# A change to a kernel

A Trainium2 kernel in Tile for eight cores. Each change is traced through the code before it is run; then its result is given, and at the end why.

## The inputs

From the reference program:

~~~python
kernel_name = 'mk_adj_ffn_d1_adj_r2_4bbfe2'
~~~

The reference program's inputs, by name, type and shape, before any split over the cores:

~~~text
x: bfloat16 [16, 512, 128]
adj: bfloat16 [16, 512, 512]
L0_gnn_gamma: bfloat16 [128]
L0_gnn_beta: bfloat16 [128]
L0_gnn_W_self: bfloat16 [128, 128]
L0_gnn_W_neigh: bfloat16 [128, 128]
L0_ffn_Wg: bfloat16 [128, 8]
L0_ffn_bg: bfloat16 [8]
L0_ffn_bias: bfloat16 [8]
L0_ffn_W1: bfloat16 [8, 128, 256]
L0_ffn_b1: bfloat16 [8, 256]
L0_ffn_W2: bfloat16 [8, 256, 128]
L0_ffn_b2: bfloat16 [8, 128]
~~~

## The kernel

This version passes the check below.

~~~python
import re
import concourse.bass as bass
import concourse.tile as tile
from concourse import mybir
from concourse.libnrt import PhysicalAddress, get_dma_mask_from_physical, logical_to_physical_core_id
from concourse.masks import make_identity
BF = mybir.dt.bfloat16
F32 = mybir.dt.float32
AF = mybir.ActivationFunctionType
OP = mybir.AluOpType
AX = mybir.AxisListType
ET = mybir.EngineType
P = 128
NB = 2
NE = 8
EPS = 1e-5
DVE_T = (21, 30)
PIECES = (((0, 4),), ((0, 2), (2, 4)))
HALF = {"h0": (0, 2), "h1": (2, 4), "h": (0, 4)}
ORDER = """
    warm9 st0 row00:V sta0 row01:V xh02:V dp0 row02:A row03:V xh01:V so10 si10 so20 xh03:V xh00:V si20 so30 tp0
    warm1 D0:V aff0:A si30 st1 at01 at03 ae01 at02 dp1 ae03 at00 row11:V ae02 z0 warm3 so11 row12:V sta1 zs0:V
    ae00 xh13:G row13:A xh11:V pre0h0 xh12:V gbias row10:V xh10:G so21 b1p si11 abs0h0 pre0h1 so31 si21 D1:V
    exp0h0 tp1 abs0h1 si31 q0h0 at12 ln0h0 at10 aff1:V exp0h1 at13 ae12 x20h0 z1 q0h1 ln0h1 at11 warm4 zs1:V ae10
    ae11 x20h1 ls0h0 ae13 b1t pre1h bp ls0h1 la0h0 ap0h0 la0h1 b2p warm1 abs1h ap0h1 b2f exp1h q1h b2a t20 warm2
    xe0 ln1h up4 lg0 up11 ev4:A g10 up1 ev11:A up14 x21h gx0 ev1:A up2 warm1 g20 ev2:A up7 ls1h ev7:A t30 warm2
    ev14:A up15 cT0:V la1h up0 ev15:A d00 ap1h up6 ev0:A up3 ev6:A up12 t21 ev3:A up5 xe1 sc0:V sc1:G up13 ev5:A
    dn0 sc3:V lg1 sc2:V ev12:A dn3 sc5:G sc4:V dn1 ev13:A dn2 g11 up27 up25 ev27:A sc6:G up23 sc7:V dn5 sc11:V gx1
    dn4 ev25:A g21 up18 sc13:G dn11 ev23:A dn6 sc12:V up31 ev18:A t31 sc15:V sc14:G dn12 cT1:V ev31:A up24 up10
    ev24:A dn7 up8 ev10:A dn14 up19 dn13 ev8:A sc10:V up9 dn15 ev19:A sc8:V dn10 up21 ev9:A up20 dn8 sc19:V sc18:G
    ev20:A d01 sc9:V up26 ev21:V dn9 ev26:A sc20:G dn19 res0 dn18 dn21 sc25:V up22 up16 sc26:V ev22:A dn20 sc23:V
    dn26 ev16:A sc24:V up17 sc22:G dn23 sc27:V ev17:A dn24 sc31:V up29 sc16:V up30 ev29:A sc17:G dn22 ev30:V dn31
    up28 dn25 sc29:V ev28:A dn27 dn30 dn16 sc28:V dn17 dn28 dn29 res1
"""
def input_shard_spec():
    ax = ("core_a", "core_b", "hbm")
    return {"x": (ax, None, None), "adj": (ax, None, None)}
def kernel(tc, ins, outs):
    nc = tc.nc
    pid = nc.sync.partition_id()
    with (
        tc.sbuf_pool(name="const", bufs=1) as cp,
        tc.psum_pool(name="pz", bufs=3) as pz,
        tc.psum_pool(name="pm", bufs=1) as pm,
        tc.psum_pool(name="py", bufs=2) as py,
    ):
        every = cp.tile([P, 8, NB, 4, 128], BF, name="every")
        sems = sum(len(p) for p in PIECES)
        with tc.collective(replica_groups=[list(range(8))], shared_outs=[every[:]], sems=sems) as cc:
            with tc.manual_schedule(engines={ET.PE, ET.Activation, ET.DVE, ET.Pool}):
                Kernel(tc, ins, outs[0], pid, cp, pz, pm, py, every, cc).run()
class Kernel:
    def __init__(self, tc, ins, out, pid, cp, pz, pm, py, every, cc):
        self.tc, self.nc, self.ins, self.out, self.pid = tc, tc.nc, ins, out, pid
        self.cp, self.pz, self.pm, self.py, self.every, self.cc = cp, pz, pm, py, every, cc
        self.t = [dict() for _ in range(NB)]
        self.zt, self.downs = {}, [0] * NB
    def run(self):
        self.load()
        eng = {"V": self.nc.vector, "A": self.nc.scalar, "G": self.nc.gpsimd}
        for tok in ORDER.split():
            name, _, e = tok.partition(":")
            e = eng.get(e)
            key, num, half = re.fullmatch(r"(so1|so2|so3|si1|si2|si3|x2|t2|t3|g1|g2|b1p|b1t|b2p|b2f|b2a|d0|[A-Za-z]+)(\d*)(h\d?)?", name).groups()
            fn = getattr(self, "o_" + key)
            if key in ("up", "ev", "sc", "sp", "dn", "warm"):
                args = [int(num)]
            else:
                args = [int(ch) for ch in num]
            if half:
                args += HALF[half]
            fn(*args, **({"eng": e} if e is not None else {}))
    def sb(self, b, name, shape, dt=F32):
        if name not in self.t[b]:
            self.t[b][name] = self.cp.tile(shape, dt, name=f"{name}{b}")
        return self.t[b][name]
    def ps(self, b, name, shape, dt=F32, tag=None):
        if name not in self.t[b]:
            self.t[b][name] = self.pm.tile(shape, dt, name=f"{name}{b}", tag=tag or f"m{b}")
        return self.t[b][name]
    def load(self):
        nc, cp, ins = self.nc, self.cp, self.ins
        nc.scalar.preload_act_table_set("natural_log_exp_and_others")
        xv = [ins["x"][b].rearrange("(p c) f -> p c f", c=4) for b in range(NB)]
        av = [ins["adj"][b].rearrange("(p c) j -> p c j", c=4) for b in range(NB)]
        for b in range(NB):
            self.sb(b, "x", [P, 4, 128], BF)
            self.sb(b, "adj", [P, 4, 512], BF)
        gam = cp.tile([P, 1], BF, name="gam")
        bet = cp.tile([P, 1], BF, name="bet")
        self.wsn = wsn = cp.tile([P, 2, 128], BF, name="wsn")
        self.wg = wg = cp.tile([P, NE], BF, name="wg")
        self.bgb = bgb = cp.tile([P, 2, NE], BF, name="bgb")
        self.w1 = w1 = cp.tile([P, NE, 256], BF, name="w1")
        self.w2 = w2 = cp.tile([P, NE, 2, 128], BF, name="w2")
        self.b1r = b1r = cp.tile([NE, 256], BF, name="b1r")
        self.b2r = b2r = cp.tile([NE, 128], BF, name="b2r")
        x, adj = [self.t[b]["x"] for b in range(NB)], [self.t[b]["adj"] for b in range(NB)]
        with self.tc.manual_schedule(engines={ET.SP}):
            nc.sync.dma_start(out=x[0][:], in_=xv[0])
            nc.sync.dma_start(out=adj[0][:, 0:2, :], in_=av[0][:, 0:2, :])
            nc.sync.dma_start(out=adj[0][:, 2:4, :], in_=av[0][:, 2:4, :])
            nc.sync.dma_start(out=wsn[:, 1, :], in_=ins["L0_gnn_W_neigh"][:, :])
            nc.sync.dma_start(out=wsn[:, 0, :], in_=ins["L0_gnn_W_self"][:, :])
            nc.sync.dma_start(out=x[1][:], in_=xv[1])
            nc.sync.dma_start(out=adj[1][:], in_=av[1])
            nc.sync.dma_start(out=w1[:], in_=ins["L0_ffn_W1"][:].rearrange("e d h -> d e h"))
            nc.sync.dma_start(out=w2[:], in_=ins["L0_ffn_W2"][:].rearrange("e (p k) d -> p e k d", k=2))
        self.ident = ident = cp.tile([P, P], BF, name="ident")
        self.ones = cp.tile([P, 1], BF, name="ones")
        self.zero = cp.tile([P, 512], BF, name="zero")
        nc.vector.memset(self.zero[:], 0.0)
        nc.vector.memset(self.ones[:], 1.0)
        nc.gpsimd.dma_start(out=gam[:], in_=ins["L0_gnn_gamma"][:].rearrange("(p o) -> p o", o=1))
        nc.gpsimd.dma_start(out=bet[:], in_=ins["L0_gnn_beta"][:].rearrange("(p o) -> p o", o=1))
        make_identity(nc, ident[:])
        nc.gpsimd.dma_start(out=b1r[:], in_=ins["L0_ffn_b1"][:, :])
        nc.gpsimd.dma_start(out=b2r[:], in_=ins["L0_ffn_b2"][:, :])
        nc.gpsimd.dma_start(out=wg[:], in_=ins["L0_ffn_Wg"][:, :])
        nc.gpsimd.dma_start(out=bgb[:, 0, :], in_=ins["L0_ffn_bg"][:].partition_broadcast(P))
        nc.gpsimd.dma_start(out=bgb[:, 1, :], in_=ins["L0_ffn_bias"][:].partition_broadcast(P))
        self.gb32 = cp.tile([P, 2], F32, name="gb32")
        nc.gpsimd.tensor_copy(self.gb32[:, 0:1], gam[:])
        nc.gpsimd.tensor_copy(self.gb32[:, 1:2], bet[:])
        for b in range(NB):
            nc.gpsimd.memset(self.sb(b, "cT", [P, 512], BF)[:], 0.0)
        self.wcat = cp.tile([P, 128], BF, name="wcat")
        nc.gpsimd.tensor_add(self.wcat[:], wsn[:, 0, :], wsn[:, 1, :])
        self.gbias = cp.tile([P, NE], F32, name="gbias")
        self.res = cp.tile([P, NB, 4, 128], BF, name="res")
        self.dummy = self.py.tile([P, 512], F32, name="dummy", tag="y")
    def o_gbias(self):
        self.nc.gpsimd.tensor_add(self.gbias[:], self.bgb[:, 0, :], self.bgb[:, 1, :])
    def o_warm(self, n):
        for _ in range(n):
            self.nc.tensor.matmul(self.dummy[:], self.zero[:, :128], self.zero[:], start=True, stop=True)
    def o_b1p(self):
        b1v = self.b1r[:].rearrange("e (p k) -> e p k", k=2)
        self.b1p = self.pm.tile([P, 2, NE], BF, name="b1p", tag="s")
        for k in range(2):
            self.nc.tensor.transpose(self.b1p[:, k, :], b1v[:, :, k], self.ident[:NE, :NE])
    def o_b1t(self):
        self.b1t = self.cp.tile([P, 2, NE], F32, name="b1t")
        self.nc.scalar.copy(self.b1t[:], self.b1p[:])
    @staticmethod
    def folded(b):
        return [(g % 16 // 2, g % 2) for g in DVE_T if g // 16 == b]
    def o_bp(self):
        nc, cp = self.nc, self.cp
        self.nb1t = cp.tile([P, 2, NE], F32, name="nb1t")
        nc.gpsimd.tensor_scalar(self.nb1t[:], self.b1t[:], -1.0, None, op0=OP.mult)
        self.b2e, self.b1d = [], []
        for b in range(NB):
            b2e = cp.tile([P, 128], BF, name=f"b2e{b}")
            nc.gpsimd.memset(b2e[:], 0.0)
            self.b2e.append(b2e)
            b1d = cp.tile([P, 2, NE, NE], BF, name=f"b1d{b}")
            self.b1d.append(b1d)
            if self.folded(b):
                nc.gpsimd.memset(b1d[:], 0.0)
            else:
                nc.gpsimd.tensor_copy(b2e[:NE, :], self.b2r[:])
            for e, k in self.folded(b):
                nc.gpsimd.tensor_copy(b1d[:, k, e, e : e + 1], self.b1t[:, k, e : e + 1])
    def o_b2p(self):
        self.b2p = {}
        for b in range(NB):
            tiles = self.folded(b)
            if tiles:
                self.b2p[b] = self.pm.tile([NE, 128], F32, name="b2p", tag="s")
            for n, (e, k) in enumerate(tiles):
                self.nc.tensor.matmul(
                    self.b2p[b][:], self.b1d[b][:, k, e, :], self.w2[:, e, k, :], start=(n == 0), stop=(n == len(tiles) - 1)
                )
    def o_b2f(self):
        self.b2f = {}
        for b, p in self.b2p.items():
            self.b2f[b] = self.cp.tile([NE, 128], F32, name=f"b2f{b}")
            self.nc.scalar.copy(self.b2f[b][:], p[:])
    def o_b2a(self):
        for b, f in self.b2f.items():
            self.nc.gpsimd.tensor_tensor(self.b2e[b][:NE, :], f[:], self.b2r[:], op=OP.add)
    def o_st(self, b):
        nc, x = self.nc, self.t[b]["x"]
        bs, mv, vv = self.sb(b, "bs", [P, 4, 6]), self.sb(b, "mv", [P, 4, 2]), self.sb(b, "vv", [P, 4])
        for c in range(4):
            nc.vector.bn_stats(bs[:, c, :], x[:, c, :])
        for c in range(4):
            nc.vector.bn_aggr(mv[:, c, :], bs[:, c, :])
        nc.vector.tensor_scalar(vv[:], mv[:, :, 1], 1.0 + EPS, EPS * EPS, op0=OP.mult, op1=OP.add)
    def o_sta(self, b):
        vv, rs = self.t[b]["vv"], self.sb(b, "rs", [P, 4])
        self.nc.scalar.activation(vv[:], vv[:], AF.Ln)
        self.nc.scalar.activation(rs[:], vv[:], AF.Exp, scale=-0.5)
    def o_dp(self, b):
        av = self.t[b]["adj"][:].rearrange("p c (q k) -> p c k q", k=4)
        dp = self.ps(b, "dp", [P, 4], tag="s")
        for k in range(4):
            for c in range(4):
                self.nc.tensor.matmul(dp[:, k : k + 1], av[:, c, k, :], self.ones[:], start=(c == 0), stop=(c == 3))
    def o_row(self, b, c, eng):
        adj, din, junk = self.t[b]["adj"][:, c, :], self.sb(b, "din", [P, 4])[:, c : c + 1], self.sb(b, "junk", [P, 4, 512], BF)
        if eng is self.nc.scalar:
            eng.activation(junk[:, c, :], adj, AF.Copy, accum_out=din)
        else:
            eng.tensor_scalar(junk[:, c, :], adj, 1.0, 0.0, op0=OP.mult, op1=OP.add, accum_out=din)
    def inv1(self, b, d, name, sign):
        s, m = self.sb(b, name, [P, 4]), self.sb(b, name + "m", [P, 4])
        self.nc.vector.tensor_scalar(s[:], d[:], 1e-18, None, op0=OP.max)
        self.nc.vector.tensor_scalar(m[:], d[:], 0.0, sign, op0=OP.not_equal, op1=OP.mult)
    def inv2(self, b, name):
        s = self.t[b][name]
        self.nc.scalar.activation(s[:], s[:], AF.Ln)
        self.nc.scalar.activation(s[:], s[:], AF.Exp, scale=-0.5)
    def inv3(self, b, name):
        s, m = self.t[b][name], self.t[b][name + "m"]
        self.nc.vector.tensor_mul(s[:], s[:], m[:])
    def o_so1(self, b):
        self.inv1(b, self.t[b]["dp"], "so", -1.0)
    def o_so2(self, b):
        self.inv2(b, "so")
    def o_so3(self, b):
        self.inv3(b, "so")
    def o_si1(self, b):
        self.inv1(b, self.t[b]["din"], "si", 1.0)
    def o_si2(self, b):
        self.inv2(b, "si")
    def o_si3(self, b):
        self.inv3(b, "si")
    def o_D(self, b, eng):
        D = self.sb(b, "D", [P, 4, 128], BF)
        for c in range(4):
            s = self.t[b]["so"][:, c : c + 1]
            if eng is self.nc.scalar:
                eng.activation(D[:, c, :], self.ident[:], AF.Copy, scale=s)
            else:
                eng.tensor_scalar(D[:, c, :], self.ident[:], s, None, op0=OP.mult)
    def o_xh(self, b, c, eng):
        t, xh = self.t[b], self.sb(b, "xh", [P, 4, 128], BF)
        eng.tensor_scalar(xh[:, c, :], t["x"][:, c, :], t["mv"][:, c, 0:1], t["rs"][:, c : c + 1], op0=OP.subtract, op1=OP.mult)
    def o_tp(self, b):
        tp = self.ps(b, "tp", [P, 4, 128], BF)
        for c in range(4):
            self.nc.tensor.transpose(tp[:, c, :], self.t[b]["xh"][:, c, :], self.ident[:])
    def o_aff(self, b, eng):
        xnT, g = self.sb(b, "xnT", [P, 4, 128], BF), self.gb32
        if eng is self.nc.scalar:
            eng.activation(xnT[:], self.t[b]["tp"][:], AF.Identity, scale=g[:, 0:1], bias=g[:, 1:2])
        else:
            eng.tensor_scalar(xnT[:], self.t[b]["tp"][:], g[:, 0:1], g[:, 1:2], op0=OP.mult, op1=OP.add)
    def o_at(self, b, k):
        t = self.t[b]
        av = t["adj"][:].rearrange("p c (q k) -> p c k q", k=4)
        a = self.zt[b, k] = self.pz.tile([P, 4, 128], F32, name="at", tag="z")
        for c in range(4):
            self.nc.tensor.matmul(a[:, c, :], av[:, c, k, :], t["D"][:, c, :], start=True, stop=True)
    def o_ae(self, b, k):
        self.nc.scalar.copy(self.sb(b, "adjT", [P, 4, 4, 128], BF)[:, k, :, :], self.zt[b, k][:])
    def o_z(self, b):
        zp = self.ps(b, "zp", [P, 4, 128])
        for c in range(4):
            self.nc.tensor.matmul(zp[:, c, :], self.t[b]["xnT"][:, c, :], self.wsn[:, 1, :], start=True, stop=True)
    def o_zs(self, b, eng):
        t, zs = self.t[b], self.sb(b, "zs", [P, 4, 128], BF)
        if eng is self.nc.scalar:
            for c in range(4):
                eng.activation(zs[:, c, :], t["zp"][:, c, :], AF.Copy, scale=t["si"][:, c : c + 1])
        else:
            eng.tensor_tensor(zs[:], t["zp"][:], t["si"][:].unsqueeze(2).to_broadcast([P, 4, 128]), op=OP.mult)
    def pre(self, b, c0, c1):
        t = self.t[b]
        return t["pre2"][:, c0 - 2 : c1 - 2, :] if "pre2" in t and c0 >= 2 else t["pre"][:, c0:c1, :]
    def o_pre(self, b, c0, c1):
        nc, t = self.nc, self.t[b]
        if c0:
            t["pre2"] = self.py.tile([P, 2, 128], F32, name="pre2", tag="y")
        else:
            self.ps(b, "pre", [P, 4, 128])
        for c in range(c0, c1):
            pre = self.pre(b, c, c + 1)
            nc.tensor.matmul(pre, t["xnT"][:, c, :], self.wcat[:], start=True, stop=False)
            for k in range(4):
                nc.tensor.matmul(pre, t["adjT"][:, k, c, :], t["zs"][:, k, :], start=False, stop=(k == 3))
    def o_abs(self, b, c0, c1):
        ab = self.sb(b, "ab", [P, 4, 128])
        self.nc.scalar.activation(ab[:, c0:c1, :], self.pre(b, c0, c1), AF.Abs)
    def o_exp(self, b, c0, c1):
        ab = self.t[b]["ab"][:, c0:c1, :]
        self.nc.scalar.activation(ab, ab, AF.Exp, scale=-1.0)
    def o_ln(self, b, c0, c1):
        ab = self.t[b]["ab"][:, c0:c1, :]
        self.nc.scalar.activation(ab, ab, AF.Ln, bias=1.0)
    def o_q(self, b, c0, c1):
        t, q = self.t[b], self.sb(b, "q", [P, 4, 128])
        self.nc.vector.scalar_tensor_tensor(
            q[:, c0:c1, :], self.pre(b, c0, c1), 0.0, t["x"][:, c0:c1, :], op0=OP.max, op1=OP.add
        )
    def o_x2(self, b, c0, c1):
        t, x2 = self.t[b], self.sb(b, "x2", [P, 4, 128])
        self.nc.vector.tensor_add(x2[:, c0:c1, :], t["q"][:, c0:c1, :], t["ab"][:, c0:c1, :])
    def o_ls(self, b, c0, c1):
        nc, t = self.nc, self.t[b]
        st, mv, rs = self.sb(b, "st2", [P, 4, 6]), self.sb(b, "mv2", [P, 4, 2]), self.sb(b, "rs2", [P, 4])
        for c in range(c0, c1):
            nc.vector.bn_stats(st[:, c, :], t["x2"][:, c, :])
        for c in range(c0, c1):
            nc.vector.bn_aggr(mv[:, c, :], st[:, c, :])
        nc.vector.tensor_scalar(rs[:, c0:c1], mv[:, c0:c1, 1], EPS, None, op0=OP.add)
    def o_la(self, b, c0, c1):
        rs = self.t[b]["rs2"][:, c0:c1]
        self.nc.scalar.activation(rs, rs, AF.Ln)
        self.nc.scalar.activation(rs, rs, AF.Exp, scale=-0.5)
    def o_ap(self, b, c0, c1):
        t, xh = self.t[b], self.sb(b, "xh2", [P, 4, 128], BF)
        for c in range(c0, c1):
            self.nc.vector.tensor_scalar(
                xh[:, c, :], t["x2"][:, c, :], t["mv2"][:, c, 0:1], t["rs2"][:, c : c + 1], op0=OP.subtract, op1=OP.mult
            )
    def o_t2(self, b):
        tp = self.ps(b, "tp2", [P, 4, 128], BF)
        for c in range(4):
            self.nc.tensor.transpose(tp[:, c, :], self.t[b]["xh2"][:, c, :], self.ident[:])
    def o_xe(self, b):
        self.nc.scalar.copy(self.sb(b, "xhT", [P, 4, 128], BF)[:], self.t[b]["tp2"][:])
    def o_lg(self, b):
        lg = self.ps(b, "lg", [P, 4, NE], tag="s")
        for c in range(4):
            self.nc.tensor.matmul(lg[:, c, :], self.t[b]["xhT"][:, c, :], self.wg[:], start=True, stop=True)
    def o_g1(self, b):
        nc, t = self.nc, self.t[b]
        l, v8, d1, mk = (self.sb(b, n, [P, 4, NE]) for n in ("l", "v8", "d1", "mk"))
        nc.vector.tensor_tensor(l[:], t["lg"][:], self.gbias[:].unsqueeze(1).to_broadcast([P, 4, NE]), op=OP.add)
        for c in range(4):
            nc.vector.max(v8[:, c, :], l[:, c, :])
        nc.vector.tensor_tensor(d1[:], l[:], v8[:, :, 0:1].to_broadcast([P, 4, NE]), op=OP.subtract)
        nc.vector.tensor_tensor(mk[:], l[:], v8[:, :, 1:2].to_broadcast([P, 4, NE]), op=OP.is_ge)
    def o_gx(self, b):
        self.nc.scalar.activation(self.sb(b, "ex", [P, 4, NE])[:], self.t[b]["d1"][:], AF.Exp)
    def o_g2(self, b):
        nc, t = self.nc, self.t[b]
        mk, sm, cw = t["mk"], self.sb(b, "sm", [P, 4]), self.sb(b, "cw", [P, 4, 4, NE], BF)
        nc.vector.tensor_mul(mk[:], mk[:], t["ex"][:])
        nc.vector.tensor_reduce(sm[:], mk[:], axis=AX.X, op=OP.add)
        nc.vector.reciprocal(sm[:], sm[:])
        nc.vector.tensor_tensor(
            cw[:],
            mk[:].unsqueeze(2).to_broadcast([P, 4, 4, NE]),
            sm[:].unsqueeze(2).unsqueeze(3).to_broadcast([P, 4, 4, NE]),
            op=OP.mult,
        )
    def o_t3(self, b):
        tp = self.ps(b, "tp3", [32, 4, 128], BF)
        for c in range(4):
            self.nc.tensor.transpose(tp[:, c, :], self.t[b]["cw"][:, c, :, :].rearrange("p r e -> p (r e)"), self.ident[:])
    def o_cT(self, b, eng):
        nc, t = self.nc, self.t[b]
        cT, cb = t["cT"], self.sb(b, "cb", [P, NE, 512], BF)
        copy = eng.copy if eng is nc.scalar else eng.tensor_copy
        copy(cT[:32, :], t["tp3"][:].rearrange("p c t -> p (c t)"))
        cv = cT[:32, :].rearrange("(r e) t -> r e t", e=NE)
        for e in range(NE):
            nc.sync.dma_start(out=cb[:, e, :], in_=cv[:, e, :].unsqueeze(1).to_broadcast([4, 32, 512]))
    def o_up(self, g):
        b, e, k = g // 16, g % 16 // 2, g % 2
        z = self.zt[g] = self.pz.tile([P, 512], F32, name="z", tag="z")
        w1v = self.w1[:, e, :].rearrange("d (p k) -> d k p", k=2)
        self.nc.tensor.matmul(z[:], w1v[:, k, :], self.t[b]["xhT"][:].rearrange("p c t -> p (c t)"), start=True, stop=True)
    def o_ev(self, g, eng):
        b, e, k = g // 16, g % 16 // 2, g % 2
        t, z = self.t[b], self.zt[g]
        h = self.sb(b, "h", [P, NE, 2, 512], BF)[:, e, k, :]
        if g in DVE_T:
            eng.scalar_tensor_tensor(h, z[:], self.nb1t[:, k, e : e + 1], t["cb"][:, e, :], op0=OP.max, op1=OP.mult)
        else:
            eng.activation(h, z[:], AF.Relu, bias=self.b1t[:, k, e : e + 1])
    def o_sc(self, g, eng):
        t, h = self.t[g // 16], self.t[g // 16]["h"][:, g % 16 // 2, g % 2, :]
        eng.tensor_mul(h, h, t["cb"][:, g % 16 // 2, :])
    def o_sp(self, g, eng):
        t, h = self.t[g // 16], self.t[g // 16]["h"][:, g % 16 // 2, :, :]
        eng.tensor_mul(h, h, t["cb"][:, g % 16 // 2, :].unsqueeze(1).to_broadcast([P, 2, 512]))
    def o_d0(self, b):
        nc, t = self.nc, self.t[b]
        y = t["y"] = self.py.tile([P, 4, 128], F32, name="y", tag="y")
        nc.tensor.matmul(y[:].rearrange("p c f -> p (c f)"), self.zero[:, :128], self.zero[:], start=True, stop=False)
        for c in range(4):
            nc.tensor.matmul(y[:, c, :], t["cT"][:, c * 128 : (c + 1) * 128], self.b2e[b][:], start=False, stop=False)
    def o_dn(self, g):
        b, e, k = g // 16, g % 16 // 2, g % 2
        t = self.t[b]
        self.downs[b] += 1
        for c in range(4):
            self.nc.tensor.matmul(
                t["y"][:, c, :],
                t["h"][:, e, k, c * 128 : (c + 1) * 128],
                self.w2[:, e, k, :],
                start=False,
                stop=(self.downs[b] == 16 and c == 3),
            )
    def o_res(self, b):
        t = self.t[b]
        for c0, c1 in PIECES[b]:
            cs = slice(c0, c1)
            self.nc.vector.tensor_tensor(self.res[:, b, cs, :], t["y"][:, cs, :], t["x2"][:, cs, :], op=OP.add)
        self.send(b)
    def send(self, b):
        tc, cc, every, res = self.tc, self.cc, self.every, self.res
        sems = cc.sems[sum(len(p) for p in PIECES[:b]) :][: len(PIECES[b])]
        for arm in tc.SwitchCoreId([ET.Pool], n=256):
            me = arm.logical % 8
            if me:
                peer = PhysicalAddress.from_phys(
                    logical_to_physical_core_id(arm.logical - me, arm.node_id_4), node_id=arm.node_id_4
                )
                for sem, (c0, c1) in zip(sems, PIECES[b]):
                    cc.remote_dma(
                        every[:, me, b, c0:c1, :],
                        res[:, b, c0:c1, :],
                        remote_sem=sem,
                        pid=peer.pnc,
                        routing_id=peer.rid,
                        dma_engine_mask=get_dma_mask_from_physical(arm.pa.phys, peer.phys),
                    )
            else:
                n_eng = sum(
                    bin(
                        get_dma_mask_from_physical(
                            logical_to_physical_core_id(arm.logical + r, arm.node_id_4), arm.pa.phys
                        )
                    ).count("1")
                    for r in range(1, 8)
                )
                if b == 0:
                    cc.wait_entry_barrier(synchronizes=[every[:]])
                for sem, (c0, c1) in zip(sems, PIECES[b]):
                    cc.wait_inc(sem, n_eng, acquire=[every[:, 1:, b, c0:c1, :]])
        ov = self.out[:].rearrange("(r b) (p c) f -> b p r c f", b=NB, c=4)[b]
        for c0, c1 in PIECES[b]:
            self.nc.sync.dma_start(out=ov[:, 0, c0:c1], in_=res[:, b, c0:c1, :], cond=(self.pid == 0))
            self.nc.sync.dma_start(out=ov[:, 1:, c0:c1], in_=every[:, 1:, b, c0:c1, :], cond=(self.pid == 0))
~~~

## The check

Each version is built for the chip and then run in the instruction-level simulator with its race detector on. The run must end, and the outputs must be finite and agree with the reference within bounds. A version can fail by a data race, a semaphore race, a deadlock, NaN or inf, wrong values, a read of memory that it has not written, or a refusal by the build. The simulator fills memory that was never written with NaN and refuses most reads of bytes that still belong to an earlier tile. Tile gives a tile its slot at its first write; tiles of one tag take their slots in the order in which the code first writes them, while other ready work may be reordered; a deadlock over slots is found when the kernel is built.

## Change 1, to the kernel above

~~~diff
--- before.py
+++ after.py
@@ -358,8 +358,10 @@
         copy = eng.copy if eng is nc.scalar else eng.tensor_copy
         copy(cT[:32, :], t["tp3"][:].rearrange("p c t -> p (c t)"))
         cv = cT[:32, :].rearrange("(r e) t -> r e t", e=NE)
-        for e in range(NE):
-            nc.sync.dma_start(out=cb[:, e, :], in_=cv[:, e, :].unsqueeze(1).to_broadcast([4, 32, 512]))
+        for e in range(0, NE, 2):
+            nc.sync.dma_start(
+                out=cb[:, e : e + 2, :], in_=cv[:, e : e + 2, :].unsqueeze(1).to_broadcast([4, 32, 2, 512])
+            )
     def o_up(self, g):
         b, e, k = g // 16, g % 16 // 2, g % 2
         z = self.zt[g] = self.pz.tile([P, 512], F32, name="z", tag="z")
~~~

### Trace

1. The diff has one hunk, in `o_cT`. The loop `for e in range(NE)` becomes `range(0, NE, 2)`, so eight DMAs on the SP queue become four per batch `b`. The destination grows from `cb[:, e, :]` to `cb[:, e : e + 2, :]`. The source grows from `cv[:, e, :]` broadcast to `[4, 32, 512]`, to `cv[:, e : e + 2, :]` broadcast to `[4, 32, 2, 512]`. Tiles touched are `cT` (read) and `cb` (written). No PSUM bank, pool tag or explicit semaphore changes.

2. Coverage of the destination. The trips are e = 0, 2, 4, 6, writing `cb` rows 0:2, 2:4, 4:6 and 6:8. All eight slices are written exactly once. Each trip writes 128 × 2 × 512 = 131072 elements, and the source names 4 × 32 × 2 × 512 = 131072. The counts agree, so no slice of `cb` is left unwritten.

3. Ordering. Do the readers still wait on the right transfer? `o_sc` reads `t["cb"][:, g % 16 // 2, :]`, and `o_ev` reads `t["cb"][:, e, :]` for g = 21 and 30. Expert 1 is now delivered by the e = 0 DMA, expert 7 by the e = 6 DMA. Tile derives each wait from the bytes accessed, so `sc2` waits on the first transfer and `sc14` on the fourth. The SP queue loses four issues per batch and gains none. `cT` is copied by `copy(cT[:32, :], ...)` before the first DMA in program order, and that dependency stays. No cycle appears, because no new writer or slot exists.

4. The source pattern, dimension by dimension. `cT` is `[P, 512]` bf16: one partition row is 512 elements, 1024 bytes. `cv = cT[:32, :].rearrange("(r e) t -> r e t", e=NE)` gives r stepping 8 partitions with count 4, e stepping 1 partition with count 8, and t stepping 1 element.

   Before the change, the integer index `e` is folded into the start partition. The pattern is r: 8 partitions × 4; broadcast: step 0 × 32; t: 1 × 512. Only dim 0 moves between partitions.

   After the change, trip e = 0 has r: 8 partitions × 4; step 0 × 32; **e: one whole partition × 2**; t: 1 × 512. The partition now changes in dim 0 and again in dim 2.

5. Is that a legal SBUF operand of a DMA? The Trainium skill's page "DMA: Bandwidth & Descriptors" says that the descriptor generator takes the partition from dim 0 only and applies later steps inside that partition's row. A non-leading dimension that steps whole partitions is therefore mis-addressed. Its exemption, a destination walked through a shape register, does not fit: this is a source with a static shape. The transfer issues from `nc.sync`, so it is a hardware-generated DMA.

   With real numbers for e = 0, r = 0: the element for expert 1 should come from partition 1, bytes 0 to 1023 of `cT`. By that rule it comes from partition 0, bytes 1024 to 2047 past the start of `cT`, outside the tile. Trips e = 2, 4 and 6 do the same from partitions 2, 4 and 6. Every odd expert is affected, in both batches.

6. Can the dimensions be merged so that the pattern becomes legal? r steps 8 partitions and e steps 1 with count 2, and a step-0 dimension lies between them. t runs 512 elements, the full row, yet the next e row lies in another partition, so e and t are not one run inside a partition. Four dimensions remain. The destination does merge, e and t being 1024 contiguous elements per partition. The other DMAs shown collapse to at most three: `w2` joins k with d, and `ov[:, 1:, c0:c1]` joins c with f. This is the only transfer that needs four.

7. What would follow if it were built? The odd experts' gates would be whatever lies after `cT`, for example a neighbouring tile of the `const` pool. `h` would be scaled by that in `o_sc`, and `y` and `out` would be wrong or contain unwritten bytes. The same skill page describes such a pattern as one that can build and run, so wrong values are the second possibility. The printed lines do not show the builder's own check.

8. Weighing. Coverage, counts and ordering close. The fault is the source operand: a second partition step in a non-leading dimension, in a four-dimension pattern that cannot be reduced. It is present on every schedule and in the first `cT0` transfer. The earliest place to meet it is the build, as an operand the hardware rules do not allow. If the build lets it through, finite wrong gates for odd experts come next, then a read outside the tile. The forecast is a refusal by the build.

Verdict before the run: the build refuses it (chance of passing: 12 in 100).

### Result

The version read memory that it had not written, or went out of bounds.

~~~text
concourse.bass_interp.WorkerFailure: Worker process crashed during simulation: 1 (exit code 1), 2 (exit code 1), 3 (exit code 1), 4 (exit code 1), 5 (exit code 1), 6 (exit code 1), 7 (exit code 1), 8 (exit code 1)
Worker 1 raised ValueError: cT0_159: access pattern [[4096, 4], [0, 32], [1, 1024]] at element offset 0, with 2-byte elements, spans bytes [0, 2048) of each partition, counted from the tensor's first byte there, but the tensor's bytes there are [0, 1024). On trn2 a run past the end does not wrap into the next partition: it lands on whatever is allocated after the tensor in the same one. Keep the access inside the tensor, or allocate one tensor that covers the whole range
(The other workers' errors are in this exception's `raised`, and on stderr.)
~~~

## Trying a fix

Step 5 found it. The message's `[[4096, 4], [0, 32], [1, 1024]]` is `cv[:, e : e + 2, :]`: expert 1 read from partition 0, bytes 1024 to 2047, beyond `cT0`'s 1024. Repair: keep four paired DMAs, and put each expert's successor beside it in its own partition.

~~~diff
--- before.py
+++ after.py
@@ -124,5 +124,5 @@
         nc.gpsimd.tensor_copy(self.gb32[:, 1:2], bet[:])
         for b in range(NB):
-            nc.gpsimd.memset(self.sb(b, "cT", [P, 512], BF)[:], 0.0)
+            nc.gpsimd.memset(self.sb(b, "cT", [P, 2, 512], BF)[:], 0.0)
         self.wcat = cp.tile([P, 128], BF, name="wcat")
         nc.gpsimd.tensor_add(self.wcat[:], wsn[:, 0, :], wsn[:, 1, :])
@@ -339,5 +339,5 @@
     def o_g2(self, b):
         nc, t = self.nc, self.t[b]
-        mk, sm, cw = t["mk"], self.sb(b, "sm", [P, 4]), self.sb(b, "cw", [P, 4, 4, NE], BF)
+        mk, sm, cw = t["mk"], self.sb(b, "sm", [P, 4]), self.sb(b, "cw", [P, 4, 5, NE], BF)
         nc.vector.tensor_mul(mk[:], mk[:], t["ex"][:])
         nc.vector.tensor_reduce(sm[:], mk[:], axis=AX.X, op=OP.add)
@@ -345,21 +345,23 @@
         nc.vector.tensor_tensor(
             cw[:],
-            mk[:].unsqueeze(2).to_broadcast([P, 4, 4, NE]),
-            sm[:].unsqueeze(2).unsqueeze(3).to_broadcast([P, 4, 4, NE]),
+            mk[:].unsqueeze(2).to_broadcast([P, 4, 5, NE]),
+            sm[:].unsqueeze(2).unsqueeze(3).to_broadcast([P, 4, 5, NE]),
             op=OP.mult,
         )
     def o_t3(self, b):
-        tp = self.ps(b, "tp3", [32, 4, 128], BF)
-        for c in range(4):
-            self.nc.tensor.transpose(tp[:, c, :], self.t[b]["cw"][:, c, :, :].rearrange("p r e -> p (r e)"), self.ident[:])
+        tp = self.ps(b, "tp3", [32, 2, 4, 128], BF)
+        for c in range(4):
+            cw = self.t[b]["cw"][:, c, :, :].rearrange("p r e -> p (r e)")
+            for i in range(2):
+                self.nc.tensor.transpose(tp[:, i, c, :], cw[:, i : i + 32], self.ident[:])
     def o_cT(self, b, eng):
         nc, t = self.nc, self.t[b]
         cT, cb = t["cT"], self.sb(b, "cb", [P, NE, 512], BF)
         copy = eng.copy if eng is nc.scalar else eng.tensor_copy
-        copy(cT[:32, :], t["tp3"][:].rearrange("p c t -> p (c t)"))
-        cv = cT[:32, :].rearrange("(r e) t -> r e t", e=NE)
+        copy(cT[:32, :, :], t["tp3"][:].rearrange("p i c t -> p i (c t)"))
+        cv = cT[:32, :, :].rearrange("(r e) i t -> r e i t", e=NE)
         for e in range(0, NE, 2):
             nc.sync.dma_start(
-                out=cb[:, e : e + 2, :], in_=cv[:, e : e + 2, :].unsqueeze(1).to_broadcast([4, 32, 2, 512])
+                out=cb[:, e : e + 2, :], in_=cv[:, e, :, :].unsqueeze(1).to_broadcast([4, 32, 2, 512])
             )
     def o_up(self, g):
@@ -387,5 +389,5 @@
         nc.tensor.matmul(y[:].rearrange("p c f -> p (c f)"), self.zero[:, :128], self.zero[:], start=True, stop=False)
         for c in range(4):
-            nc.tensor.matmul(y[:, c, :], t["cT"][:, c * 128 : (c + 1) * 128], self.b2e[b][:], start=False, stop=False)
+            nc.tensor.matmul(y[:, c, :], t["cT"][:, 0, c * 128 : (c + 1) * 128], self.b2e[b][:], start=False, stop=False)
     def o_dn(self, g):
         b, e, k = g // 16, g % 16 // 2, g % 2
~~~

Partition 8r+e now holds experts e and e+1 in its 1024 elements, so each of the four sources stays inside its row. The fifth copy in `cw` fills the shifted transpose's last column. `tp3` takes 2 * 4 * 128 * 2 = 2048 bytes, exactly one bank, and `cT` grows by 1024 bytes per partition. `o_d0` keeps the unshifted half. The remaining risk is a build refusal of the 34-byte-row views or the odd column start, which seems small. Chance of passing: 88 in 100.

The patched version passed the check.

The passing run confirms that the paired sources stay inside `cT`; the patched version was not run on a chip. It cures the fault and keeps four DMAs per batch. It costs four extra transposes per batch, a doubled `cT` copy and more space. The forecast's "34-byte-row views" is wrong: 32 bf16 columns are 64 bytes. "Partition 8r+e now holds experts e and e+1" fails at e = 7, whose second half, expert 0, is not sent.

## Why change 1 failed

The Trainium skill's DMA page decides the case: partitions come from dim 0 only, and a run past the row's end stays in that partition. Before the change, the integer index `e` only chose the start partition, and t ended with the row. A chip would be harmed: the page reports, measured on trn2, that such a source builds and reads what is allocated after the tensor.

The trace in hindsight. Steps 4 and 5 found the cause. Step 6 then went wrong: "e and t are not one run inside a partition. Four dimensions remain." It assumed that dimensions merge only where the partition layout allows it. The message shows them merged by flat element arithmetic: e's step of 512 equals t's count of 512, so three dimensions remain. "This is the only transfer that needs four" is false too.

Step 8 rested the refusal on that four-dimension count and on the build rejecting what the hardware rules forbid, although step 7 had said that the printed lines show no builder check and step 5 cited a page on which such a pattern builds and runs. Step 7 named wrong values as the second possibility, and step 8 ranked them ahead of the read outside the tile. The simulator stopped at the access, before any value was compared. The counts in step 2 hold.

To carry over. When a DMA's integer index over partitions becomes a slice, check whether a later dimension of the SBUF operand now steps a whole row. For a source such as this one that is a fault whether or not the dimensions merge, since the step stays inside the partition. If that step equals the count of the dimension inside it, the dimensions can merge into a run past the tile's end, and the Trainium skill's DMA page reports that such a pattern builds, so out of bounds outranks a refusal.
